# A change to a kernel

A Trainium2 kernel in raw Bass. Each change is traced through the code before it is run; then its result is given, and at the end why.

## The inputs

From the reference program:

~~~python
kernel_name = 'mk_conv_preact_d4_conv_nchw128_r4_27c86f'
~~~

The reference program's inputs, by name, type and shape:

~~~text
x: float32 [2, 32, 64, 64]
L0_conv_mean_table: float32 [16, 16, 32]
L0_conv_std_table: float32 [16, 16, 32]
L0_conv_weight: float32 [1, 32, 1, 1]
L0_conv_bias: float32 [1, 32, 1, 1]
L1_conv_gn_weight: float32 [32]
L1_conv_gn_bias: float32 [32]
L1_conv_w1: float32 [64, 32]
L1_conv_b1: float32 [64]
L1_conv_w2: float32 [32, 64]
L1_conv_b2: float32 [32]
L2_conv_ln_w: float32 [32]
L2_conv_ln_b: float32 [32]
L2_conv_W_in: float32 [128, 32]
L2_conv_conv_w: float32 [64, 4]
L2_conv_conv_b: float32 [64]
L2_conv_W_xproj: float32 [34, 64]
L2_conv_W_dt: float32 [64, 2]
L2_conv_b_dt: float32 [64]
L2_conv_A_log: float32 [64, 16]
L2_conv_D: float32 [64]
L2_conv_W_out: float32 [32, 64]
L3_conv_weight: float32 [32, 288]
L3_conv_offset_w: float32 [18, 32, 3, 3]
L3_conv_mask_w: float32 [9, 32, 3, 3]
~~~

## The kernel

This version passes the check below. Parts that the changes do not touch are left out, as marked.

~~~python
import concourse.bass as bass
import numpy as np
from concourse import mybir
from contextlib import ExitStack
F32 = mybir.dt.float32
BF16 = mybir.dt.bfloat16
U32 = mybir.dt.uint32
ALU = mybir.AluOpType
ACT = mybir.ActivationFunctionType
AX = mybir.AxisListType
P = 128
B, C, H, W = 2, 32, 64, 64
L = H * W
HALF = L // 2
BANK = 512
# ... lines 16 to 18 left out
PAIRS = DS // 2
CHUNK = 1024
NCHUNK = L // CHUNK
TAPS = 9
SLOTS = 5
GROUPS = L // P
# ... lines 25 to 27 left out
(M_IDENT, M_OWN, M_PRE, M_PAIR, M_CENTER, M_MEAN, M_LAP, M_DOWN, M_UPR, M_UP, M_UP0, M_PICKB) = range(12)
# ... lines 29 to 45 left out
W_OFF = W_SUM + 128
W_L3 = W_OFF + 3 * 32
NW = W_L3 + 4 * 32
# ... lines 49 to 60 left out
def build(nc, x, mats, vecs, wts, bic, anchors, base, sel, out):
    ctx = ExitStack()
    with ctx:
# ... lines 64 to 70 left out
        wt = sb("wt", [P, NW])
        PS = ctx.enter_context(nc.psum_tensor("PS", [P, 8, BANK], F32))
        def M(k, rows=slice(0, P), cols=slice(0, P)):
            return mat[rows, k, cols]
        def V(k, n=1, rows=slice(0, P)):
            return vec[rows, k:k + n]
        ident = M(M_IDENT)
        x_half = x.rearrange("b c (h y) w -> b h c (y w)", h=2)
        vchain = Chain(sem("dve_own"))
        def banks(first, n, rows=slice(0, P)):
            return PS[rows, first:first + n, :].rearrange("p b n -> p (b n)")
        def tell(engine, ins, signal, n=1):
# ... lines 83 to 93 left out
        def gn_bank_stats(v, q, rows=slice(0, P)):
            vchain(v, nc.vector.bn_stats(st6[rows, q, :], X[rows, q * BANK:(q + 1) * BANK]))
        def gn_partition_stats(v, rows=slice(0, P), banks_done=False):
# ... lines 97 to 103 left out
        def variance(v, n, eps, rows=slice(0, P)):
# ... lines 105 to 108 left out
        with ExitStack() as stage:
# ... lines 110 to 121 left out
            with nc.Block() as block:
                @block.sync
                def _(sp):
                    for b in range(B):
# ... lines 126 to 130 left out
                    sp.dma_start(wt[:, :], wts).then_inc(rest_in, 16)
# ... lines 132 to 149 left out
                def _(pe):
                    pe.wait_ge(mat_in, 16)
                    pe.wait_ge(stats0, 1)
                    nc.tensor.matmul(PS[:, 0, 0:2], M(M_OWN), S2[:, :], start=True, stop=True)
                    nc.tensor.matmul(PS[:, 0, 2:4], M(M_PRE), S2[:, :], start=True, stop=True).then_inc(totals0, 1)
                    pe.wait_ge(d_ready, 1)
                    for s in range(2):
                        last = nc.tensor.transpose(PS[0:3, 1, s * P:s * P + P], D[:, s, :], ident)
# ... lines 158 to 161 left out
                    for n in range(4):
                        for s in range(2):
                            last = nc.tensor.matmul(PS[:, 4 * s + n, :], LMS[:, s, :], bicubic[:, n * BANK:(n + 1) * BANK],
# ... lines 165 to 167 left out
                def _(v):
# ... lines 169 to 194 left out
                    for n in range(4):
                        cols = slice(n * BANK, (n + 1) * BANK)
# ... lines 197 to 201 left out
        with ExitStack() as stage:
            def tile(name, shape, dt=F32):
                return stage.enter_context(nc.sbuf_tensor(name, shape, dt))
            G = tile("G", [P, HALF])
            GR = tile("GR", [P, WP, C])
            GD = tile("GD", [P, WP, C])
            GU = tile("GU", [P, WP, C])
            NPROD = 8
            prod = tile("prod", [P, NPROD, WP, C])
# ... lines 211 to 213 left out
            mmT = tile("mmT", [2, B])
            mmB = tile("mmB", [B, 2])
# ... lines 216 to 242 left out
            def weighted(engine, k, slot):
                return engine.tensor_tensor(prod[:, slot, 0:W, :], (GU, GR, GD)[k // 3][:, k % 3:k % 3 + W, :],
                                            wk[:, k, :].unsqueeze(2).to_broadcast([P, W, C]), ALU.mult)
# ... lines 246 to 248 left out
            with nc.Block() as block:
                @block.vector
                def _(v):
# ... lines 252 to 280 left out
                    tell(v, nc.vector.tensor_scalar(avg[:, 1:W + 1], avg[:, 1:W + 1], 1.0 / C, None, ALU.mult), S["lap_in"])
# ... lines 282 to 304 left out
                    tell(v, nc.vector.tensor_reduce(mmT[:, :], PS[0:2, 7, 0:P].rearrange("s (b y) -> s b y", b=B), AX.X, ALU.max), S["mmT_ready"])
                    v.wait_ge(S["mmB_done"], 1)
                    tell(v, nc.vector.tensor_copy(mmB[:, :], PS[0:B, 7, 0:2]), S["mmB_ready"])
# ... lines 308 to 351 left out
                    for n in range(4):
                        v.wait_ge(S["agg_done"], n + 1)
                        vchain(v, nc.vector.transpose(enh[:, :].rearrange("p (y x) -> p x y", x=W)[:, 16 * n:16 * n + 16, :],
                                                      PS[:, n, :].rearrange("p (x c) -> p x c", c=C)))
                    v.wait_ge(S["affine_done"], 1)
                    for n in range(4):
                        cols = slice(n * BANK, (n + 1) * BANK)
                        tell(v, nc.vector.tensor_tensor(enh[:, cols], G[:, cols], enh[:, cols], ALU.add), S["enh_ready"], n + 1)
                    vchain(v, nc.vector.tensor_tensor(X[:, :], X[:, :], enh[:, :], ALU.add))
                    for n in range(4):
                        v.wait_ge(S["f_psum"], n + 1)
                        vchain(v, nc.vector.scalar_tensor_tensor(X[:, n * BANK:(n + 1) * BANK], PS[:, n, :], V(V_B2),
                                                                 X[:, n * BANK:(n + 1) * BANK], ALU.add, ALU.add))
                        gn_bank_stats(v, n)
                @block.scalar
                def _(act):
# ... lines 368 to 371 left out
                    for k, sign in enumerate((1.0, -1.0)):
                        nc.scalar.activation(signs[:, k, :], ident, ACT.Copy, scale=sign).then_inc(S["signs_ready"], 1)
# ... lines 374 to 377 left out
                    for j, dst in enumerate((GD, GU)):
                        act.wait_ge(S["shift_done"], j + 1)
                        nc.scalar.activation(dst[:, :, :].rearrange("p x c -> p (x c)"), banks(0, 5)[:, 0:WP * C],
                                             ACT.Copy).then_inc(S["gd_ready"], 1)
# ... lines 382 to 385 left out
                    for m in range(8):
                        act.wait_ge(S["h_psum"], m + 1)
                        nc.scalar.activation(hid[:, m % 2, (m // 2) * BANK:(m // 2 + 1) * BANK], PS[:, 4 + m % 4, :],
                                             ACT.Relu, bias=V(V_B1)).then_inc(S["h_ready"], 1)
                @block.tensor
                def _(pe):
                    pe.wait_ge(S["stats1"], 1)
                    nc.tensor.matmul(PS[:, 0, 0:2], M(M_OWN), S2[:, :], start=True, stop=True).then_inc(S["totals1"], 1)
                    pe.wait_ge(S["gn_stats"], 1)
                    nc.tensor.matmul(PS[:, 7, 0:2], M(M_PAIR), gn2[:, 0:2], start=True, stop=True).then_inc(S["gn_totals"], 1)
                    pe.wait_ge(S["gr_ready"], 1)
                    flat = GR[:, :, :].rearrange("p x c -> p (x c)")
                    def shift_rows(k):
                        for n in range(5):
                            hi = min((n + 1) * BANK, WP * C)
                            last = nc.tensor.matmul(PS[:, n, 0:hi - n * BANK], M(k), flat[:, n * BANK:hi], start=True, stop=True)
# ... lines 402 to 404 left out
                    nc.tensor.matmul(PS[:, 6, 0:W], M(M_LAP), avg[:, 1:W + 1], start=True, stop=True).then_inc(S["lap_done"], 1)
# ... lines 406 to 408 left out
                    for dx in (-1, 0, 1):
                        o = PS[:, 5, (1 + dx) * W:(2 + dx) * W]
                        nc.tensor.matmul(o, M(M_UP), VD[:, 1 - dx, 1 + dx:1 + dx + W], start=True, stop=False)
                        last = nc.tensor.matmul(o, M(M_UP0), VD[:, 1 + dx, 1:W + 1], start=False, stop=True)
                    last.then_inc(S["dm_done"], 1)
                    pe.wait_ge(S["mm_ready"], 1)
                    nc.tensor.transpose(PS[0:2, 7, 0:P], mm[:, :], ident).then_inc(S["mmT_done"], 1)
                    pe.wait_ge(S["rn_ready"], 1)
                    nc.tensor.matmul(PS[:, 6, 0:WP], M(M_UPR), rn[:, 1, :], start=True, stop=True)
                    nc.tensor.matmul(PS[:, 6, WP:2 * WP], M(M_DOWN), rn[:, 1, :], start=True, stop=True).then_inc(S["rn_shift_done"], 1)
                    pe.wait_ge(S["mmT_ready"], 1)
                    nc.tensor.transpose(PS[0:2, 7, 0:2], mmT[:, :], M(M_IDENT, slice(0, 2), slice(0, 2))).then_inc(S["mmB_done"], 1)
                    pe.wait_ge(S["mmB_ready"], 1)
                    nc.tensor.matmul(PS[:, 7, 0:2], M(M_PICKB, slice(0, B)), mmB[:, :], start=True, stop=True).then_inc(S["rng_done"], 1)
# ... lines 423 to 426 left out
                    nc.tensor.matmul(PS[:, 2, :], signs[:, 0, :], counts[:, 0:BANK], start=True, stop=False)
                    nc.tensor.matmul(PS[:, 3, 0:W], signs[:, 0, :], counts[:, BANK:BANK + W], start=True, stop=False)
                    gains = cmps[:, :, :].rearrange("p k x -> p (k x)")
                    for d in range(1, TAPS):
# ... lines 431 to 433 left out
                        if n > 1:
                            nc.tensor.matmul(PS[:, 2, d * W:BANK], signs[:, 0, :], gains[:, lo:hi - W], start=False, stop=False)
# ... lines 436 to 439 left out
                    for t, slot in enumerate(order):
                        pe.wait_ge(S["prod_ready"], t + 1)
                        for n in range(4):
                            last = nc.tensor.matmul(PS[:, n, :], ident,
                                                    prod[:, slot, 0:W, :].rearrange("p x c -> p (x c)")[:, n * BANK:(n + 1) * BANK],
# ... lines 445 to 449 left out
                    def ffn_out(m):
                        n, r = m // 2, m % 2
                        pe.wait_ge(S["h_ready"], m + 1)
                        last = nc.tensor.matmul(PS[64 * r:64 * r + 64, n, :], wt[:, W_TWO:W_TWO + 64],
                                                hid[:, r, n * BANK:(n + 1) * BANK], start=True, stop=True)
                        if r == 1:
                            last.then_inc(S["f_psum"], 1)
                    for n in range(4):
                        pe.wait_ge(S["enh_ready"], n + 1)
                        for r in range(2):
# ... lines 460 to 462 left out
                            nc.tensor.matmul(PS[:, 4 + m % 4, :], wt[:, W_ONE + P * r:W_ONE + P * r + P],
                                             enh[:, n * BANK:(n + 1) * BANK], start=True, stop=True).then_inc(S["h_psum"], 1)
# ... lines 465 to 469 left out
        XN = sb("XN", [P, B, L])
        UZ = sb("UZ", [P, 2 * L])
# ... lines 472 to 478 left out
        selb = sb("selb", [96, 2, PAIRS, P], BF16)
        g = sb("ln_g", [P, HALF])
        xn_in = [[sem(f"xn_in{b}{h}") for h in range(2)] for b in range(B)]
# ... lines 482 to 492 left out
        with ExitStack() as stage:
# ... lines 494 to 498 left out
            with nc.Block() as block:
# ... lines 500 to 507 left out
                def _(pe):
                    nc.tensor.matmul(PS[0:DI, 4, 0:P], wt[0:2, W_DTA:W_DTA + DI], wt[0:2, W_DTB:W_DTB + P],
                                     start=True, stop=True).then_inc(S["dt_psum"], 1)
                    pe.wait_ge(S["stats"], 1)
                    nc.tensor.matmul(PS[:, 0, 0:2], M(M_OWN), S2[:, :], start=True, stop=True).then_inc(S["totals"], 1)
                    pe.wait_ge(S["g_ready"], 1)
                    for n in range(4):
                        nc.tensor.matmul(PS[:, n, :], M(M_CENTER), g[:, n * BANK:(n + 1) * BANK], start=True,
                                         stop=True).then_inc(S["centered"], 1)
                    pe.wait_ge(S["w_done"], 1)
                    for n in range(4):
                        pe.wait_ge(S["squared"], n + 1)
                        nc.tensor.matmul(PS[:, 4 + n, :], M(M_MEAN), sq[:, n * BANK:(n + 1) * BANK], start=True,
                                         stop=True).then_inc(S["var_done"], 1)
                @block.scalar
                def _(act):
# ... lines 524 to 526 left out
                    part = lambda n: sq[:, n * BANK:(n + 1) * BANK]
# ... lines 528 to 537 left out
                    for n in range(4):
                        cols = slice(n * BANK, (n + 1) * BANK)
# ... lines 540 to 544 left out
                def _(v):
# ... lines 546 to 554 left out
                    vchain(v, nc.vector.tensor_tensor(wx[:, :], wt[:, W_INX:W_INX + P], wt[:, W_CONV:W_CONV + P], ALU.mult))
                    vchain(v, nc.vector.tensor_scalar(bdt20[:, :], V(V_BDT), 20.0, None, ALU.subtract))
                    vchain(v, nc.vector.tensor_scalar(diagD[:, :], ident, V(V_D), None, ALU.mult))
                    v.wait_ge(S["expA_done"], 1)
                    vchain(v, nc.vector.tensor_scalar(negA[:, :], negA[:, :], -1.0, None, ALU.mult))
                    v.wait_ge(S["sel_in"], 16)
                    vchain(v, nc.vector.tensor_copy(selb[:, :, :, :].rearrange("p a b c -> p (a b c)"), selw[:, :]))
                    v.wait_ge(S["dt_psum"], 1)
                    vchain(v, nc.vector.memset(wdt[DI:P, :], 0.0))
                    tell(v, nc.vector.tensor_copy(wdt[0:DI, :], PS[0:DI, 4, 0:P]), S["w_done"])
                    for n in range(4):
                        cols = slice(n * BANK, (n + 1) * BANK)
                        v.wait_ge(S["rstd_done"], n + 1)
                        nc.vector.tensor_tensor(sq[:, cols], PS[:, n, :], sq[:, cols], ALU.mult).then_inc(S["normed"], 1)
        scratch = sb("scratch", [P, 9 * CHUNK])
        def chunk_buffer(k, n=1):
            return scratch[:, k * CHUNK:(k + n) * CHUNK]
        dl = XN[:, 0, :]
        du = chunk_buffer(0)
        def resid(c):
            return chunk_buffer(2 + c % 2)
        hs = chunk_buffer(3)
        dA = chunk_buffer(4, 2).rearrange("p (s n) -> p s n", s=2)
        dBC = chunk_buffer(6, 2).rearrange("p (s n) -> p s n", s=2)
        parts = sb("parts", [96, L], BF16)
        prime = sb("prime", [P, 16])
        carry = sb("carry", [P, PAIRS])
        pr = {n: sem("proj_" + n) for n in ("xc_psum", "z_psum", "u_done", "z_done", "dt_psum", "v_ready", "bc_psum",
                                            "hi_done", "r_read", "clamp_done", "exp_done", "log_done", "mid_done", "parts_ready", "delta_ready")}
        sc = {n: sem("scan_" + n) for n in ("b_psum", "c_psum", "b_used", "exp_done", "h_done", "hc_done", "y_done", "y_used",
                                            "dbu_done", "du_done",
                                            "o_psum")}
        l3 = {n: sem("l3_" + n) for n in (
            "stats", "totals", "sqrt_go", "sqrt_done", "g_ready", "corner_ready", "right_ready", "shift_done", "below_in", "below_ready", "table_in",
            "zeroed", "g3_in", "g3_ready", "off_psum", "mask_in", "mask_exp", "base_in", "resid_in",
            "idx_ready", "prod_done", "rows_done", "sum_done", "turn_done", "t_read", "o_read", "out_dma")}
        gathered = [sem(f"gathered{k}") for k in range(SLOTS)]
        GLEN = (H + 2) * W
        G3s = [sb("G3", [96, GLEN])[:, :], UZ[0:96, 0:GLEN]]
        tabs = [t.rearrange("p (x k c) -> p x k c", k=4, c=C)
                for t in (chunk_buffer(0, 8), XN[:, :, :].rearrange("p b n -> p (b n)"))]
        temps = [XN[:, 0, :], scratch]
        tables = [nc.dram_tensor(f"corner_table_{b}", (L, 4 * C), F32, kind="Internal").ap() for b in range(B)]
        idx_all = sb("idx_all", [P, (B * GROUPS + SLOTS) * TAPS], U32)
        idx_slot = sb("idx_slot", [P, SLOTS, TAPS], U32)
        coef = sb("coef", [P, B * GROUPS, TAPS, 4])
        got = sb("got", [P, SLOTS, TAPS, 4, C])
        got_flat = got[:, :, :, :, :].rearrange("p s t k c -> p (s t k c)")
        log_tmps = [got_flat[:, 0:L], chunk_buffer(4, 4)]
        Bs = [chunk_buffer(1), chunk_buffer(2)]
        dBu = [chunk_buffer(8), got_flat[:, L:L + CHUNK]]
        dus = [chunk_buffer(0), chunk_buffer(4)]
        prodg = sb("prodg", [P, TAPS, 4, C])
        COL = 4 * P
# ... lines 609 to 614 stand in the diff
            for tap in range(TAPS):
                pool.indirect_dma_start(got[:, slot, tap, :, :].rearrange("p k c -> p (k c)"), None, tables[b],
                                        bass.IndirectOffsetOnAxis(ap=index[:, tap:tap + 1], axis=0)
                                        ).then_inc(gathered[slot], 16)
        def group_weigh(v, G, slot, uses):
            v.wait_ge(gathered[slot], uses * (16 * TAPS) + 16 * TAPS)
            v.nop(nofuse=True)
            nc.vector.tensor_copy(idx_slot[:, slot, :], idx_all[:, bass.ds((G + SLOTS) * TAPS, TAPS)])
            if not isinstance(G, int) or G:
                v.wait_ge(l3["sum_done"], G)
            tell(v, nc.vector.tensor_tensor(prodg[:, :, :, :].rearrange("p t k c -> p (t k) c"),
                                            got[:, slot, :, :, :].rearrange("p t k c -> p (t k) c"),
                                            coef[:, bass.ds(G, 1), :, :].rearrange("p o t k -> p (o t k)").unsqueeze(2).to_broadcast([P, TAPS * 4, C]),
                                            ALU.mult), l3["prod_done"], G + (SLOTS + 1))
            tell(v, nc.vector.tensor_tensor(prodg[:, 6:9, 0:2, :], prodg[:, 6:9, 0:2, :], prodg[:, 6:9, 2:4, :], ALU.add),
                 l3["rows_done"], G + 1)
            colg = colgs[slot]
            v.wait_ge(l3["turn_done"], G + 1)
            nc.vector.tensor_tensor(colg[:, 0:3 * P].rearrange("p (t k c) -> p t (k c)", k=2, c=C),
                                    prodg[:, 0:6, 0:2, :].rearrange("p t k c -> p t (k c)"),
                                    prodg[:, 0:6, 2:4, :].rearrange("p t k c -> p t (k c)"), ALU.add)
            nc.vector.tensor_tensor(colg[:, 3 * P:3 * P + 3 * C].rearrange("p (t c) -> p t c", c=C),
                                    prodg[:, 6:9, 0, :], prodg[:, 6:9, 1, :], ALU.add).then_inc(l3["sum_done"], 1)
        def group_transpose(pe, G, slot):
            pe.wait_ge(l3["sum_done"], G + 1)
            pe.wait_ge(l3["t_read"], G + 1)
            for r in range(4):
                last = nc.tensor.transpose(PS[:, 6, r * P:r * P + P], colgs[slot][:, r * P:r * P + P], ident)
            return last
        def group_copy(act, G):
            act.wait_ge(l3["turn_done"], G + (SLOTS + 1))
            nc.scalar.activation(colT[:, :], PS[:, 6, :], ACT.Copy).then_inc(l3["t_read"], 1)
        def group_pixels(t, g):
            return t[:, 0:L].rearrange("c (q n) -> c q n", q=4)[:, :, bass.ds(g * 32, 32)]
        def group_multiply(pe, b, G, g):
            pe.wait_ge(l3["t_read"], G + 2)
            pe.wait_ge(l3["o_read"], G + 1)
            for r in range(4):
                nc.tensor.matmul(PS[0:C, 7, 0:P], wt[:, W_L3 + C * r:W_L3 + C * r + C], colT[:, r * P:r * P + P],
                                 start=(r == 0), stop=False)
            return nc.tensor.matmul(PS[0:C, 7, 0:P], M(M_IDENT, slice(0, 96), slice(0, C)), group_pixels(G3s[b], g),
                             start=False, stop=True)
        def group_out(act, b, G, g):
            act.wait_ge(l3["turn_done"], G + (SLOTS + 2))
            act.nop(nofuse=True)
            nc.scalar.activation(group_pixels(G3s[b][0:C, :], g), PS[0:C, 7, 0:P].rearrange("c (q n) -> c q n", q=4),
                                 ACT.Copy).then_inc(l3["o_read"], 1)
        def tensor_turn(pe, G):
            if G >= 2:
                b = (G - 2) // GROUPS
                if (G - 2) % GROUPS == 0:
                    pe.wait_ge(l3["resid_in"], 32 * (b + 1))
                last = group_multiply(pe, b, G - 2, G - 2 - b * GROUPS)
            if 1 <= G < B * GROUPS + 1:
                last = group_transpose(pe, G - 1, (G - 1) % SLOTS)
            if G >= 1:
                last.then_inc(l3["turn_done"], 1)
        def tensor_turn_in_loop(pe, b, G, g, k):
            group_multiply(pe, b, G - 2, g - 2)
            group_transpose(pe, G - 1, (k - 1) % SLOTS).then_inc(l3["turn_done"], 1)
        def scalar_turn(act, G):
            if G >= 2:
                b = (G - 2) // GROUPS
                group_out(act, b, G - 2, G - 2 - b * GROUPS)
            if 1 <= G < B * GROUPS + 1:
                group_copy(act, G - 1)
# ... lines 681 to 686 stand in the diff
        def nothing(k):
            pass
        def project_delta(v, b, c):
            cols = bass.ds(c * CHUNK, CHUNK)
            v.wait_ge(pr["v_ready"], c + (4 * b + 1))
            v.wait_ge(pr["log_done"], c + (4 * b + 1))
            nc.vector.tensor_tensor(dl[:, cols], dl[:, cols], log_tmps[b][:, cols], ALU.add).then_inc(pr["delta_ready"], 1)
        def project_tensor(pe, b, between=nothing):
            if b == 1:
                pe.wait_ge(l3["below_in"], 4)
                pe.wait_ge(l3["below_ready"], 4)
                pe.wait_ge(l3["mask_in"], 1)
            def tokens(n):
                cols = slice(n * BANK, (n + 1) * BANK)
                if b == 0 and n in (0, 2):
                    pe.wait_ge(xn_part[n // 2], 16 * 4)
                elif n % 4 == 0:
                    pe.wait_ge(xn_in[b][n // 4], 16 * 4)
                if n >= 2:
                    pe.wait_ge(pr["z_done"], 8 * b + n - 1)
                nc.tensor.matmul(PS[:, n % 2, :], wx[:, :], XN[:, b, cols], start=True, stop=True).then_inc(pr["xc_psum"], 1)
                nc.tensor.matmul(PS[:, 2 + n % 2, :], wt[:, W_INZ:W_INZ + P], XN[:, b, cols],
                                 start=True, stop=True).then_inc(pr["z_psum"], 1)
            def delta(c):
                pe.wait_ge(pr["u_done"], 8 * b + 2 * c + 2)
                if c:
                    pe.wait_ge(pr["v_ready"], 4 * b + c)
                for n in range(2):
                    last = nc.tensor.matmul(PS[:, 4 + n, :], wdt[:, :], u[:, (2 * c + n) * BANK:(2 * c + n + 1) * BANK],
                                            start=True, stop=True)
                last.then_inc(pr["dt_psum"], 1)
            def b_and_c(c):
                if c == 0:
                    pe.wait_ge(pr["z_done"], 8 * b + 8)
                if c >= 2:
                    pe.wait_ge(pr["r_read"], 4 * b + c - 1)
                for n in range(2):
                    last = nc.tensor.matmul(PS[0:96, 2 * (c % 2) + n, :], wt[:, W_BC:W_BC + 96],
                                            u[:, (2 * c + n) * BANK:(2 * c + n + 1) * BANK], start=True, stop=True)
                last.then_inc(pr["bc_psum"], 1)
            for n in range(4):
                tokens(n)
            delta(0)
            between(0)
            tokens(4), tokens(5), delta(1), tokens(6), tokens(7), delta(2)
            b_and_c(0), b_and_c(1)
            delta(3)
            between(1)
            b_and_c(2)
            between(2)
            b_and_c(3)
            between(3)
        def project_scalar(act, b, between=nothing):
            def gated(n):
                k = 8 * b + n
                cols = slice(n * BANK, (n + 1) * BANK)
# ... lines 743 to 746 left out
            def high(c):
                act.wait_ge(pr["bc_psum"], 4 * b + c + 1)
                nc.scalar.activation(parts[:, c * CHUNK:(c + 1) * CHUNK], banks(2 * (c % 2), 2, slice(0, 96)),
                                     ACT.Copy).then_inc(pr["hi_done"], 1)
            def middle(c):
                act.wait_ge(pr["r_read"], 4 * b + c + 1)
                nc.scalar.activation(parts[0:DI, c * CHUNK:(c + 1) * CHUNK], resid(c)[0:DI, :], ACT.Copy).then_inc(pr["mid_done"], 1)
            def exp(c):
                act.wait_ge(pr["clamp_done"], 4 * b + c + 1)
                cols = slice(c * CHUNK, (c + 1) * CHUNK)
                nc.scalar.activation(log_tmps[b][:, cols], log_tmps[b][:, cols], ACT.Exp).then_inc(pr["exp_done"], 1)
            def log(c):
                act.wait_ge(pr["exp_done"], 4 * b + c + 1)
                cols = slice(c * CHUNK, (c + 1) * CHUNK)
# ... lines 761 to 772 left out
        def project_vector(v, b, between=nothing):
            def preactivation(c):
                cols = slice(c * CHUNK, (c + 1) * CHUNK)
# ... lines 776 to 780 left out
            def left(c):
# ... lines 782 to 785 left out
                nc.vector.tensor_tensor(resid(c)[0:DI, :], banks(2 * (c % 2), 2, slice(0, DI)),
                                        parts[0:DI, c * CHUNK:(c + 1) * CHUNK], ALU.subtract).then_inc(pr["r_read"], 1)
            def low(c):
                rows = parts[0:32, c * CHUNK:(c + 1) * CHUNK]
# ... lines 790 to 807 left out
        def broadcast(pe, i, j, which, first, waited):
# ... lines 809 to 811 left out
            for n in range(2):
                last = nc.tensor.matmul(PS[:, first + n, :], selb[:, which, j, :],
                                        parts[:, bass.ds(i * CHUNK + n * BANK, BANK)], start=True, stop=True)
            last.then_inc(sc["c_psum" if which else "b_psum"], 1)
        def start_y(pe, i, c):
            pe.wait_ge(sc["y_used"], c + 1)
            for n in range(2):
                nc.tensor.matmul(PS[:, 4 + n, :], diagD[:, :], u[:, bass.ds(i * CHUNK + n * BANK, BANK)],
                                 start=True, stop=False)
        def add_states(pe, c, j):
            pe.wait_ge(sc["hc_done"], c * PAIRS + (j + 2))
            for n in range(2):
                last = nc.tensor.matmul(PS[:, 4 + n, :], wt[:, W_SUM:W_SUM + P], dBC[:, j % 2, n * BANK:(n + 1) * BANK],
# ... lines 825 to 882 left out
        def copy_b(act, s):
            act.wait_ge(sc["dbu_done"], s + 1)
            act.wait_ge(sc["b_psum"], s + 1)
            nc.scalar.activation(Bs[s % 2], banks(0, 2), ACT.Copy).then_inc(sc["b_used"], 1)
# ... lines 887 to 895 left out
        def helped_gpsimd(pool, c):
            pool.wait_ge(sc["du_done"], c + 1)
            for j in range(PAIRS):
# ... lines 899 to 902 left out
                if c + 1 < NCHUNK:
                    cols = slice((c + 1) * CHUNK, (c + 2) * CHUNK)
# ... lines 905 to 917 left out
        def helped_vector(v, c):
            for j in range(PAIRS):
# ... lines 920 to 926 left out
                if j == 0 and c:
                    gate(v, slice((c - 1) * CHUNK, c * CHUNK), c - 1)
# ... lines 929 to 931 left out
            if c == NCHUNK - 1:
                output_vector(v, 0, (0, 1))
                gate(v, slice(c * CHUNK, (c + 1) * CHUNK), c)
        def output_half(pe, b, h, n):
            q = 2 * b + h
            last = nc.tensor.matmul(PS[32 * q:32 * q + 32, n, :], wt[:, W_OUT:W_OUT + C],
                                    zy[:, h * HALF + n * BANK:h * HALF + (n + 1) * BANK], start=True, stop=True)
# ... lines 939 to 953 left out
        def output_vector(v, b, banks_of):
            rows = slice(64 * b, 64 * b + 64)
            for n in banks_of:
                cols = slice(n * BANK, (n + 1) * BANK)
# ... lines 958 to 960 left out
        def prepare(b):
            rows = slice(64 * b, 64 * b + 64)
            n = n_idx = GROUPS * TAPS
            G3, tab = G3s[b], tabs[b]
# ... lines 965 to 969 left out
            om = scratch[:, 8 * CHUNK:9 * CHUNK].rearrange("p (g k) -> p g k", k=32)
# ... lines 971 to 977 left out
            def sync(sp):
# ... lines 979 to 989 left out
                for h in range(2):
                    q = 2 * b + h
                    sp.dma_start(G3[0:C, h * HALF:(h + 1) * HALF], X[32 * q:32 * q + 32, :]).then_inc(l3["resid_in"], 16)
                sp.wait_ge(l3["table_in"], 32 * (b + 1))
            def tensor(pe, between=nothing):
                pe.wait_ge(l3["stats"], b + 1)
                nc.tensor.matmul(PS[rows, 0, 0:2], M(M_OWN, rows, rows), S2[rows, :], start=True, stop=True).then_inc(l3["totals"], 1)
                for n in range(4):
                    pe.wait_ge(l3["corner_ready"], 4 * b + n + 1)
                    nc.tensor.matmul(PS[rows, n, :], M(M_DOWN, rows, rows), tab[rows, 16 * n:16 * n + 16, 0, :],
# ... lines 1000 to 1002 left out
                for n in range(2):
                    for q in range(4):
                        for dy in range(3):
                            first = q * QUARTER + n * BANK + dy * W
                            last = nc.tensor.matmul(PS[32 * q:32 * q + 32, 4 + n, :], wt[0:96, W_OFF + 32 * dy:W_OFF + 32 * dy + 32],
                                                    G3[:, first:first + BANK], start=(dy == 0), stop=(dy == 2))
# ... lines 1009 to 1011 left out
            def scalar(act, between=nothing):
# ... lines 1013 to 1017 left out
                for n in range(4):
                    act.wait_ge(l3["shift_done"], 4 * b + n + 1)
                    nc.scalar.activation(tab[rows, 16 * n:16 * n + 16, 2, :], PS[rows, n, :].rearrange("p (x c) -> p x c", c=C),
                                         ACT.Copy).then_inc(l3["below_in"], 1)
# ... lines 1022 to 1026 left out
            def vector(v, between=nothing):
# ... lines 1028 to 1038 left out
                for n in range(4):
                    xs = slice(16 * n, 16 * n + 16)
# ... lines 1041 to 1043 left out
                v.wait_ge(l3["corner_ready"], 4 * b + 2)
                nc.vector.tensor_copy(tab[rows, 0:W // 2 - 1, 1, :], tab[rows, 1:W // 2, 0, :]).then_inc(l3["right_ready"], 1)
                v.wait_ge(l3["corner_ready"], 4 * b + 4)
                nc.vector.tensor_copy(tab[rows, W // 2 - 1:W - 1, 1, :], tab[rows, W // 2:W, 0, :]).then_inc(l3["right_ready"], 1)
                for n in range(4):
                    lo, hi = max(16 * n, 1), 16 * n + 16
                    v.wait_ge(l3["below_in"], 4 * b + n + 1)
                    nc.vector.tensor_copy(tab[rows, lo - 1:hi - 1, 3, :],
                                          PS[rows, n, (lo - 16 * n) * C:].rearrange("p (x c) -> p x c", c=C)
                                          ).then_inc(l3["below_ready"], 1)
                cols = G3.rearrange("p (y x) -> p y x", x=W)
                v.wait_ge(l3["g3_in"], 96 * (b + 1))
                vchain(v, nc.vector.memset(cols[0:32, :, 0], 0.0))
                tell(v, nc.vector.memset(cols[64:96, :, W - 1], 0.0), l3["g3_ready"], b + 1)
                between(0)
                v.wait_ge(l3["base_in"], 16 * (b + 1))
                gs = slice(b * GROUPS, (b + 1) * GROUPS)
                def positions(half):
                    part = slice(16 * half, 16 * half + 16)
                    v.wait_ge(l3["off_psum"], 2 * b + half + 1)
                    vchain(v, nc.vector.transpose(om[:, part, :].rearrange("p g k -> p (g k)"), PS[:, 4 + half, :]))
                    vchain(v, nc.vector.tensor_tensor(yx[:, part, :], om[:, part, 0:18], bases[:, part, :], ALU.add))
                def corners(half):
                    part = slice(16 * half, 16 * half + 16)
                    vchain(v, nc.vector.tensor_scalar(corner0[:, part, :], yx[:, part, :], 0.5, 0.0, ALU.subtract, ALU.max))
                    vchain(v, nc.vector.tensor_scalar(corner0[:, part, :], corner0[:, part, :], float(H - 2), ROUND, ALU.min, ALU.add))
                    vchain(v, nc.vector.tensor_scalar(corner0[:, part, :], corner0[:, part, :], ROUND, None, ALU.subtract))
                    vchain(v, nc.vector.scalar_tensor_tensor(
                        idx_all[:, b * n_idx:(b + 1) * n_idx].rearrange("p (g k) -> p g k", k=TAPS)[:, part, :],
                        corner0[:, part, 0::2], float(W), corner0[:, part, 1::2], ALU.mult, ALU.add))
                    nc.vector.memset(prime[:, 12 + 2 * b + half:13 + 2 * b + half], 0.0).then_inc(l3["idx_ready"], 1)
                positions(0)
                corners(0)
                positions(1)
                tell(v, nc.vector.tensor_copy(msk, om[:, :, 18:27]), l3["mask_in"], b + 1)
                between(1)
                corners(1)
                vchain(v, nc.vector.tensor_tensor(hat[:, 0, :, :], yx, corner0, ALU.subtract))
                vchain(v, nc.vector.tensor_scalar(hat[:, 1, :, :], hat[:, 0, :, :], 1.0, None, ALU.subtract))
                flat = hat.rearrange("p r g k -> p (r g k)")
                vchain(v, nc.vector.scalar_tensor_tensor(flat, flat, -1.0, flat, ALU.mult, ALU.min))
                vchain(v, nc.vector.tensor_scalar(flat, flat, 1.0, 0.0, ALU.add, ALU.max))
                v.wait_ge(l3["mask_exp"], b + 1)
                vchain(v, nc.vector.tensor_scalar(msk, msk, 1.0, None, ALU.add))
                vchain(v, nc.vector.reciprocal(msk, msk))
                for r in range(2):
                    vchain(v, nc.vector.tensor_tensor(cm[:, r, :, :], hat[:, r, :, 0::2], msk, ALU.mult))
                    for s in range(2):
                        vchain(v, nc.vector.tensor_tensor(coef[:, gs, :, 2 * r + s], cm[:, r, :, :], hat[:, s, :, 1::2], ALU.mult))
                between(2)
            return sync, tensor, scalar, vector
        prep = [prepare(b) for b in range(B)]
        TURN_AFTER = (0, 2, 3, 5, 7)
# ... lines 1097 to 1103 stand in the diff
            @block.sync
            def _(sp):
                load_tokens(sp, 0, 1, range(4))
                for h in range(2):
                    load_tokens(sp, 1, h, range(4))
                for b in range(B):
                    prep[b][0](sp)
                for b in range(B):
                    for first, last in ((0, EARLY), (EARLY, GROUPS)):
                        sp.wait_ge(l3["o_read"], GROUPS * b + last + 1)
                        to, source = (t.rearrange("c (q n) -> c q n", q=4)[:, :, 32 * first:32 * last]
                                      for t in (out[b].rearrange("c y x -> c (y x)"), G3s[b][0:C, 0:L]))
                        sp.dma_start(to, source).then_inc(l3["out_dma"], 16)
                sp.wait_ge(l3["out_dma"], 16 * 2 * B)
            @block.gpsimd
            def _(pool):
                for c in range(NCHUNK):
                    helped_gpsimd(pool, c)
                for b in range(B):
                    first = b * GROUPS
                    pool.wait_ge(l3["table_in"], 32 * (b + 1))
                    pool.wait_ge(l3["idx_ready"], 2 * b + 1)
                    for G in range(first, first + SLOTS):
                        group_gather(pool, b, G, G % SLOTS, idx_all[:, G * TAPS:(G + 1) * TAPS])
                    turns = GROUPS // SLOTS - 1
                    with nc.gpsimd.Fori(0, turns) as i:
                        for k in range(SLOTS):
                            slot = (first + k) % SLOTS
                            group_gather(pool, b, i * SLOTS + (first + SLOTS + k), slot, idx_slot[:, slot, :])
                    for G in range(first + SLOTS * (turns + 1), first + GROUPS):
                        group_gather(pool, b, G, G % SLOTS, idx_slot[:, G % SLOTS, :])
            @block.tensor
            def _(pe):
                project_tensor(pe, 0)
                pe.wait_ge(pr["parts_ready"], 1)
                broadcast(pe, 0, 0, 0, 0, (pr["r_read"], 3))
                pe.wait_ge(pr["parts_ready"], 4)
                broadcast(pe, 0, 1, 0, 0, (sc["b_used"], 2))
                broadcast(pe, 0, 0, 1, 2, None)
                broadcast(pe, 0, 2, 0, 0, (sc["b_used"], 3))
                for c in range(NCHUNK):
                    helped_tensor(pe, c)
                output_tensor(pe, 0)
                prep[0][1](pe)
                project_tensor(pe, 1, lambda k: tensor_turn(pe, k))
                pe.wait_ge(pr["parts_ready"], 8)
                broadcast(pe, 0, 0, 0, 0, (sc["b_used"], NCHUNK * PAIRS + 1))
                with nc.tensor.Fori(0, NCHUNK - 1) as i:
                    scan_tensor(pe, i, i + NCHUNK, lambda k: tensor_turn_in_loop(
                        pe, 0, i * TURNS + (IN_SCAN + k), i * TURNS + (IN_SCAN + k), IN_SCAN + k))
                scan_tensor(pe, NCHUNK - 1, 2 * NCHUNK - 1, lambda k: tensor_turn(pe, IN_PREPARE - TURNS + k), ends=True)
                output_tensor(pe, 1)
                prep[1][1](pe, lambda k: tensor_turn(pe, IN_PREPARE + k))
                for G in range(IN_PREPARE + 3, REST):
                    tensor_turn(pe, G)
# ... lines 1159 to 1171 stand in the diff
                copy_b(act, 0)
                for c in range(NCHUNK):
                    helped_scalar(act, c)
                prep[0][2](act)
                project_scalar(act, 1, lambda k: scalar_turn(act, k))
                act.wait_ge(pr["delta_ready"], 8)
                with nc.scalar.Fori(0, NCHUNK) as i:
                    scan_scalar(act, i, i + NCHUNK, lambda k: scalar_turn_in_loop(
                        act, 0, i * TURNS + (IN_SCAN + k), i * TURNS + (IN_SCAN + k)))
# ... lines 1181 to 1191 stand in the diff
                nc.vector.memset(colg_0[:, :], 0.0)
                for k, (signal, n) in enumerate((
                        (sc["h_done"], 2), (sc["hc_done"], 1), (sc["y_done"], 2), (sc["y_used"], 1), (sc["b_used"], 1),
                        (sc["dbu_done"], 2),
                        (l3["prod_done"], SLOTS), (l3["turn_done"], SLOTS), (l3["t_read"], 1), (l3["o_read"], 1))):
                    nc.vector.memset(prime[:, k:k + 1], 0.0).then_inc(signal, n)
                vchain(v, nc.vector.memset(carry[:, :], 0.0))
                project_vector(v, 0)
                v.wait_ge(pr["parts_ready"], 4)
                for c in range(NCHUNK):
                    helped_vector(v, c)
                output_vector(v, 0, (2, 3))
                for k in range(2):
                    v.wait_ge(xn_part[k], 16 * 4)
                for b, h in ((0, 1), (1, 0), (1, 1)):
                    v.wait_ge(xn_in[b][h], 16 * 4)
                for k in range(1, SLOTS):
                    nc.vector.memset(colgs[k][:, 3 * P + 3 * C:], 0.0)
                prep[0][3](v)
                project_vector(v, 1, lambda k: vector_turn(v, k))
                vchain(v, nc.vector.memset(carry[:, :], 0.0))
                v.wait_ge(pr["delta_ready"], 8)
                v.wait_ge(pr["parts_ready"], 8)
                with nc.vector.Fori(0, NCHUNK) as i:
                    vchain.enter(i, 1)
                    def turn(k):
                        G = i * TURNS + (IN_SCAN + k)
                        group_weigh(v, G, (IN_SCAN + k) % SLOTS, i + (IN_SCAN + k) // SLOTS)
                    scan_vector(v, i, i + NCHUNK, turn)
                vchain.leave(NCHUNK)
                output_vector(v, 1, range(4))
                prep[1][3](v, lambda k: vector_turn(v, IN_PREPARE + k))
                for G in range(IN_PREPARE + 3, REST):
                    vector_turn(v, G)
                with nc.vector.Fori(0, (B * GROUPS - REST) // SLOTS) as i:
                    for k in range(SLOTS):
                        G = i * SLOTS + (REST + k)
                        group_weigh(v, G, (REST + k) % SLOTS, i + (REST + k) // SLOTS)
def _square_constants():
    m = np.zeros((NMAT, P, P), np.float32)
    i = np.arange(P)
    m[M_IDENT] = np.eye(P)
    same_channel = i[:, None] % C == i[None, :] % C
    m[M_OWN] = 0.5 * (same_channel & (i[:, None] // 64 == i[None, :] // 64))
    m[M_PRE] = 0.5 * (same_channel & (i[:, None] // 64 == 1))
    same_quadrant = i[:, None] // C == i[None, :] // C
    m[M_PAIR] = 0.5 * (same_quadrant & (i[:, None] // 2 == i[None, :] // 2))
    m[M_MEAN] = same_quadrant / C
    m[M_CENTER] = m[M_IDENT] - m[M_MEAN]
    for b in range(B):
        for y in range(H):
            o = H * b + y
            m[M_LAP, o, o] = 4.0
# ... lines 1245 to 1281 left out
def _sample_base():
    p = np.arange(P)[:, None, None]
    g = np.arange(GROUPS)[None, :, None]
# ... lines 1285 to 1288 left out
    return np.ascontiguousarray(np.stack([y, x], axis=-1).astype(np.float32).reshape(P, GROUPS * TAPS * 2))
# ... lines 1290 to 1297 left out
def kernel(**inputs):
# ... lines 1299 to 1338 left out
    l3 = a["L3_conv_weight"].reshape(C, C, TAPS).transpose(2, 1, 0)
    for r in range(3):
        w[:, W_L3 + C * r:W_L3 + C * r + C] = np.repeat(l3[2 * r:2 * r + 2, None], 2, axis=1).reshape(P, C)
    w[0:96, W_L3 + 3 * C:W_L3 + 4 * C] = l3[6:9].reshape(96, C)
    anchors = np.zeros((32, 2, C), np.float32)
    for s, name in enumerate(("L0_conv_mean_table", "L0_conv_std_table")):
        for h in range(2):
            anchors[16 * h:16 * h + 16, s] = a[name][3:7, 4:8].reshape(16, C)
# ... lines 1347 to 1350 left out
    args.append(nc.dram_tensor("out_x", (B, C, H, W), F32, kind="ExternalOutput").ap())
# ... lines 1352 to 1354 left out
~~~

## The check

Each version is built for the chip and then run in the instruction-level simulator with its race detector on. The run must end, and the outputs must be finite and agree with the reference within bounds. A version can fail by a data race, a semaphore race, a deadlock, NaN or inf, wrong values, a read of memory that it has not written, or a refusal by the build. The simulator fills memory that was never written with NaN and refuses most reads of bytes that still belong to an earlier tile.

## Change 1, to the kernel above

~~~diff
--- before.py
+++ after.py
@@ -609,6 +609,7 @@
         colg_0 = sb("colg", [P, COL])
         colgs = [colg_0[:, :]] + [g[:, k * COL:(k + 1) * COL] for k in range(SLOTS - 1)]
         colT = sb("colT", [P, 4 * P])
+        REST = GROUPS + 2
         def group_gather(pool, b, G, slot, index):
             pool.wait_ge(l3["prod_done"], G + 1)
             pool.nop(nofuse=True)
@@ -681,6 +682,53 @@
         def scalar_turn_in_loop(act, b, G, g):
             group_out(act, b, G - 2, g - 2)
             group_copy(act, G - 1)
+        LAG, FIRST, LAST_GROUP = 4, REST - 1, B * GROUPS - 1
+        def ring_psum(G):
+            return PS[:, G % SLOTS, :]
+        def ring_colT(G):
+            return scratch[:, G % SLOTS * (4 * P):G % SLOTS * (4 * P) + 4 * P]
+        def ring_out(G):
+            return PS[0:C, 7, G % SLOTS * P:G % SLOTS * P + P] if G % SLOTS < 4 else PS[0:C, 5, 0:P]
+        def ring_transpose(pe, G):
+            pe.wait_ge(l3["sum_done"], G + 1)
+            pe.wait_ge(l3["t_read"], max(G - SLOTS, FIRST - 1) + 2)
+            for r in range(4):
+                last = nc.tensor.transpose(ring_psum(G)[:, r * P:r * P + P], colgs[G % SLOTS][:, r * P:r * P + P], ident)
+            return last
+        def ring_multiply(pe, G):
+            pe.wait_ge(l3["t_read"], G + 2)
+            pe.wait_ge(l3["o_read"], max(G - SLOTS, FIRST - 1) + 2)
+            for r in range(4):
+                nc.tensor.matmul(ring_out(G), wt[:, W_L3 + C * r:W_L3 + C * r + C], ring_colT(G)[:, r * P:r * P + P],
+                                 start=(r == 0), stop=False)
+            return nc.tensor.matmul(ring_out(G), M(M_IDENT, slice(0, 96), slice(0, C)), group_pixels(G3s[1], G - GROUPS),
+                                    start=False, stop=True)
+        def ring_tensor(pe):
+            group_multiply(pe, 1, FIRST - 1, FIRST - 1 - GROUPS)
+            for G in range(REST, LAST_GROUP + 2):
+                if G - LAG >= FIRST:
+                    ring_multiply(pe, G - LAG)
+                if G == LAST_GROUP + 1:
+                    for k in range(G - LAG + 1, LAST_GROUP):
+                        ring_multiply(pe, k)
+                ring_transpose(pe, G - 1).then_inc(l3["turn_done"], 1)
+                for n in range(20):
+                    nc.tensor.matmul(PS[:, 6, :], selb[:, 0, 0, :], parts[:, 0:BANK], start=True, stop=True)
+            ring_multiply(pe, LAST_GROUP).then_inc(l3["turn_done"], 1)
+        def ring_drain(act, G, turn):
+            act.wait_ge(l3["turn_done"], turn + SLOTS)
+            nc.scalar.activation(group_pixels(G3s[1][0:C, :], G - GROUPS), ring_out(G).rearrange("c (q n) -> c q n", q=4),
+                                 ACT.Copy).then_inc(l3["o_read"], 1)
+        def ring_scalar(act):
+            group_out(act, 1, FIRST - 1, FIRST - 1 - GROUPS)
+            for G in range(REST, LAST_GROUP + 2):
+                if G - LAG >= FIRST:
+                    ring_drain(act, G - LAG, G)
+                act.wait_ge(l3["turn_done"], G + SLOTS)
+                nc.scalar.activation(ring_colT(G - 1), ring_psum(G - 1), ACT.Copy).then_inc(l3["t_read"], 1)
+            for k in range(LAST_GROUP + 2 - LAG, LAST_GROUP):
+                ring_drain(act, k, LAST_GROUP + 1)
+            ring_drain(act, LAST_GROUP, LAST_GROUP + 2)
         def vector_turn(v, G):
             if G < B * GROUPS:
                 group_weigh(v, G, G % SLOTS, G // SLOTS)
@@ -1097,7 +1145,6 @@
         TURNS = len(TURN_AFTER)
         IN_SCAN = 4
         IN_PREPARE = IN_SCAN + NCHUNK * TURNS
-        REST = GROUPS + 2
         assert TURNS == SLOTS and (B * GROUPS - REST) % SLOTS == 0
         EARLY = 28
         with nc.Block() as block:
@@ -1159,13 +1206,7 @@
                 pe.wait_ge(l3["resid_in"], 32 * B)
                 pe.wait_ge(l3["below_in"], 4 * B)
                 pe.wait_ge(l3["below_ready"], 4 * B)
-                with nc.tensor.Fori(0, (B * GROUPS - REST) // SLOTS) as i:
-                    for k in range(SLOTS):
-                        tensor_turn_in_loop(pe, 1, i * SLOTS + (REST + k), i * SLOTS + (REST - GROUPS + k), REST + k)
-                        for n in range(20):
-                            nc.tensor.matmul(PS[:, n % 4, :], selb[:, 0, 0, :], parts[:, 0:BANK], start=True, stop=True)
-                for G in range(B * GROUPS, B * GROUPS + 2):
-                    tensor_turn(pe, G)
+                ring_tensor(pe)
             @block.scalar
             def _(act):
                 project_scalar(act, 0)
@@ -1181,11 +1222,7 @@
                 prep[1][2](act, lambda k: scalar_turn(act, IN_PREPARE + k))
                 for G in range(IN_PREPARE + 3, REST):
                     scalar_turn(act, G)
-                with nc.scalar.Fori(0, (B * GROUPS - REST) // SLOTS) as i:
-                    for k in range(SLOTS):
-                        scalar_turn_in_loop(act, 1, i * SLOTS + (REST + k), i * SLOTS + (REST - GROUPS + k))
-                scalar_turn(act, B * GROUPS)
-                scalar_turn(act, B * GROUPS + 1)
+                ring_scalar(act)
             @block.vector
             def _(v):
                 nc.vector.memset(idx_all[:, GROUPS * TAPS:], 0)
~~~

### Trace

1. The hunks, in order.
 - `REST = GROUPS + 2` moves up. GROUPS = 4096/128 = 32, so REST = 34 as before.
 - New ring helpers with LAG = 4, FIRST = 33, LAST_GROUP = 63. They touch banks 0 to 4 (`ring_psum`), banks 7 and 5 (`ring_out`), bank 6 (filler matmuls), `scratch` columns 0 to 2559 (`ring_colT`), `G3s[1]`, and the semaphores `sum_done`, `t_read`, `o_read`, `turn_done`.
 - The old `REST` line goes.
 - The tensor loop and its two final turns become `ring_tensor(pe)`.
 - The scalar loop and its two final turns become `ring_scalar(act)`.

2. Entry state. `t_read` and `o_read` are primed with 1 and `turn_done` with 5. Turn t leaves `turn_done` = t+5, so it is 38 after turn 33. Copies 0 to 32 give `t_read` = 34, and outs 0 to 31 give `o_read` = 33. `group_multiply(pe, 1, 32, 0)` waits for 34 and 33, and both are reachable. It has no increment of its own; turn 34's transpose increments to 39. `group_out` of 32 waits for 32+7 = 39. The Trainium skill states that matmuls complete in program order, so 39 covers that multiply.

3. First trips on the tensor queue. At G=34, `ring_transpose(33)` waits for `sum_done` 34 and `t_read` max(28,32)+2 = 34, and writes bank 3. ACT does out 32 (`o_read` = 34), then waits for 39 and copies bank 3 to scratch slot 3 (`t_read` = 35). At G=37 the first `ring_multiply(33)` waits for `t_read` 35 and `o_read` 34. At G=39 the transpose of 38 reuses bank 3 and waits for `t_read` 35, which is copy 33. These counts close.

4. Middle trip, G=50. Multiply 46 waits for `t_read` 48 (copy 46, ACT turn 47) and `o_read` 43 (drain 41, ACT turn 45). Transpose 49 waits for `t_read` 46 (copy 44, turn 45). Everything awaited belongs to earlier turns, so no cycle forms.

5. Last trip, G=64. Multiplies 60, 61 and 62 need `t_read` 62, 63 and 64; copy 62 is ACT turn 63, gated by `turn_done` 68, already given. They need `o_read` 57, 58 and 59; drain 57 is ACT turn 61. Transpose 63 then gives 69. ACT drains 60, copies 63 (`t_read` = 65), and drains 61 and 62. Multiply 63 needs `t_read` 65 and `o_read` 60, then gives 70; drain 63 waits for 65+5 = 70. Final `o_read` = 1+64 = 65, which matches the sync wait 32+32+1. The earlier wait of 61 means groups through 59, so pixels below group 28 of image 1 are done. No deadlock.

6. Vector side. `group_weigh` waits for `turn_done` G+1, which is turn G-4, whose transpose read group G-5 in the same `colgs` slot. The turns keep their meaning. `sum_done` still gates each transpose.

7. Does `ring_colT` overwrite live scratch? `temps[1]` is `scratch`, which `prep[1]` uses on the Vector engine; its view lines are left out. The first ring copy follows transpose 33, which follows `sum_done` 34. The Vector queue issues that sum after `prep[1][3]` and its chained `coef` writes have been consumed. The `tabs[0]` DMA was awaited through `table_in`. Groups after 33 use `coef`, `got`, `prodg`, `colgs`, not scratch. Slot 4 ends at 2560, within 9216.

8. Is scratch slot reuse ordered? Copy G+5 waits for turn G+6, and multiply G sits before turn G+4's increment. For 58, copy 63 follows turn 64 and multiply 58 was in turn 62. Closed. Every `ring_colT` read waits for its own copy through `t_read` G+2, so none is unwritten.

9. Are banks 0 to 5 free of their earlier users? The waits `below_in` 8 and `below_ready` 8 cover shift reads from banks 0 to 3. Bank 4 and 5 offset reads lie on the Vector queue before the sums that gate the ring. Bank 6: the fillers follow `t_read` 34, so copy 32 has finished reading it. The filler operands `selb` and `parts` are those of the removed loop. Closed.

10. Accumulation in bank 7. `start=True` clears written bits over the bank for quadrant 0. Each ring multiply finishes its five matmuls before another starts, and clearing bits keeps data. Undrained neighbours therefore keep their values.

11. Is bank 7 itself protected between engines? `ring_out` gives slots 0, 1, 2 and 3 separate 128-column parts of bank 7, all on partitions 0 to 31. Take groups 35 (slot 0) and 36 (slot 1). Multiply 35 runs in turn 39, which ends with `turn_done` 44. `ring_drain(act, 35, 39)` waits for exactly 44 and reads bank 7, columns 0 to 127. After that increment PE issues 20 fillers and then `ring_multiply(36)`, writing bank 7, columns 128 to 255. Its waits are `t_read` 38 (copy 36, ACT turn 37) and `o_read` max(31,32)+2 = 34 (out 32). Drain 35 raises `o_read` to 36, and nobody on PE has waited for that.

12. Could another chain supply the order? Turn 39's transpose waits only for `t_read` 35 and `sum_done` 39, and precedes 44. The Vector sums wait for `turn_done`, not for an ACT drain. So the read and the write are unordered in one bank and quadrant, though their bytes differ. The removed code waited for `o_read` G+1, the immediately preceding out, before every bank 7 write.

13. Does the filler separate them? Twenty 512-column matmuls take about 4.3 µs warm, against well under 1 µs for a drain, so a real overlap is unlikely while ACT keeps up. That is timing, not a semaphore. The tail is alike: drains 61 and 62 follow copy 63 on ACT, and multiply 63 waits only for that copy. The Trainium skill calls for a guard by bank × quadrant rather than by address, and says disjoint columns still raise `PSUM_COLLISION` when simultaneous.

14. Is the `G3s[1]` traffic safe? Drain G writes its own group's pixels after multiply G has read them; other multiplies read other columns. Closed. The new operands are legal: fp32 PSUM reads by ACT, SBUF operands for PE, and outputs within one bank.

15. Weighing. Semaphore counts, slots, coverage and values all agree. The one fault is the missing order between ACT drains and the next PE multiply in bank 7, partitions 0 to 31. The bytes are disjoint and the fillers usually keep the two apart, so a checker working only on bytes or actual overlap would let it through. A checker that orders by bank would report it at an early ring trip. The forecast leans to a bank conflict reported as a data race.

Verdict before the run: it fails with a data race (chance of passing: 42 in 100).

### Result

The version failed with a data race.

~~~text
PsumBankConflict: PSUM bank conflict (core 0): PE WRITE(PS) and the earlier Activation READ(PS) both use PSUM bank 7, partitions 0-31, and nothing orders them: the earlier instruction is Activation instruction #293 and engine PE is only synchronized with Activation instructions through #292.
Prior Instruction I-4302 : ACT Activation wait:S[l3_turn_done]>=42 out=[dt.float32@UZ_set+32:[[8192, 32], [1024, 4], [1, 32]]] in=[dt.float32@PS_set+3968:[[4096, 32], [1, 128]], 0, 1, 0] func=ActivationFunctionType.Copy  update:S[l3_o_read]++1
Current Instruction I-2890 :  PE Matmult wait:S[l3_o_read]>=34 out=[dt.float32@PS_set+3584:[[4096, 32], [1, 128]]] in=[dt.float32@scratch_set:[[9216, 128], [1, 128]], dt.float32@wt_set+1248:[[1376, 128], [1, 32]]] start_tensor_calc=True stop_tensor_calc=False tile_size=(128, 32) tile_position=(0, 0) 
~~~

## Trying a fix

Step 11 found it. The message's earlier pair is drain 33, `l3_turn_done` 42, at PS+3968, against multiply 35, `l3_o_read` 34, at PS+3584. A repair must wait for the preceding drain, except where turn 64 batches multiplies 60 to 62 before releasing their drains.

~~~diff
--- before.py
+++ after.py
@@ -698,5 +698,5 @@
         def ring_multiply(pe, G):
             pe.wait_ge(l3["t_read"], G + 2)
-            pe.wait_ge(l3["o_read"], max(G - SLOTS, FIRST - 1) + 2)
+            pe.wait_ge(l3["o_read"], (G if G == LAST_GROUP else min(G, LAST_GROUP + 1 - LAG)) + 1)
             for r in range(4):
                 nc.tensor.matmul(ring_out(G), wt[:, W_L3 + C * r:W_L3 + C * r + C], ring_colT(G)[:, r * P:r * P + P],
~~~

Multiply 35 now waits for `o_read` 36, past drain 34. Multiplies 60, 61 and 62 wait for 61, reached by drain 59 in turn 63; multiply 63 waits for 64, reached by drain 62 after `turn_done` 69. No wait depends on its own turn. Each bank 7 or 5 write then follows every drain already released. The remaining risk is a fault first exposed in the new scratch or bank users, whose earlier lines are partly left out. Chance of passing: 87 in 100.

The patched version passed the check.

The pass confirms that the added order settles the bank conflict, tail included; the patched version was not run on a chip. It cures the fault with more order than needed. "must wait for the preceding drain" is too strong: awaiting the latest released drain of the same bank suffices. Bank 5 multiply 34 now also awaits bank 7's drain 33, giving up that overlap; the five-slot ring and `LAG` stay.

## Why change 1 failed

The deciding rule is in the Trainium skill's PSUM page: two engines on one bank and 32-partition quadrant have to be kept apart, whichever bytes each touches. The ring waited for the drain five groups back, or for out 32 in groups 33 to 36 (multiply 35 among them). That protected slot reuse, but later drains of the same bank could stay unordered. Before the change `group_multiply` waited for `o_read` G+1, the immediately preceding out, and that order covered the whole bank.

On a chip, simultaneous access raises `PSUM_COLLISION` and corrupts reads. Here two filler bursts, about 8.6 µs warm, separate the pair, so an actual overlap is unsettled and not run.

The trace in hindsight. Step 11 decided it, with step 12 excluding another chain. Its example, drain 35 against multiply 36, is also unordered, but the reported pair comes earlier.

False in step 11: "Drain 35 raises `o_read` to 36"; it raises it to 37, since 1 + 36 outs have finished. False in step 13: "multiply 63 waits only for that copy"; it also waits for `o_read` 60, drain 58, which still leaves drains 61 and 62 unordered. In the patched version it waits for 64, drain 62.

The first result settles step 15's doubt: the checker orders by bank and partitions, and filler time does not count. Step 7 rested partly on left-out views of `scratch`; the pass showed no fault there.

To carry over. When a single PSUM output buffer becomes a ring, map slots to banks and check that each access, read or write, is ordered with every other engine's access to the same bank and quadrant, not only with those to its own columns.
